# A change to a kernel

A Trainium2 kernel in raw Bass. Each change is traced through the code before it is run; then its result is given, and at the end why.

## The inputs

From the reference program:

~~~python
kernel_name = 'mk_adaln_d2_jaxref_r8_0af8b9'
~~~

The reference program's inputs, by name, type and shape:

~~~text
L0_attn_x: float32 [4, 1024, 128]
L0_attn_qkv_w: float32 [128, 384]
L0_attn_qkv_b: float32 [384]
L0_attn_out_w: float32 [128, 128]
L0_attn_out_b: float32 [128]
L0_attn_proj: float32 [16, 8, 64]
L0_ffn_Wr: float32 [128, 64]
L0_ffn_br: float32 [64]
L0_ffn_Wup: float32 [64, 128, 32]
L0_ffn_bup: float32 [64, 32]
L0_ffn_Wgate: float32 [64, 128, 32]
L0_ffn_bgate: float32 [64, 32]
L0_ffn_Wdown: float32 [64, 32, 128]
L0_ffn_bdown: float32 [64, 128]
L0_c: float32 [4, 128]
L0_wmod: float32 [128, 768]
L1_attn_W_qkv: float32 [384, 128]
L1_attn_W_out: float32 [128, 128]
L1_attn_b_out: float32 [128]
L1_ffn_w_gate: float32 [352, 128]
L1_ffn_w_up: float32 [352, 128]
L1_ffn_w_down: float32 [128, 352]
L1_c: float32 [4, 128]
L1_wmod: float32 [128, 768]
~~~

## The kernel

This version passes the check below. Parts that the changes do not touch are left out, as marked.

~~~python
from contextlib import ExitStack
import concourse.bass as bass
from concourse import mybir
F32 = mybir.dt.float32
F16 = mybir.dt.float16
BF16 = mybir.dt.bfloat16
U32 = mybir.dt.uint32
ALU = mybir.AluOpType
ACT = mybir.ActivationFunctionType
AX = mybir.AxisListType
ds = bass.ds
P = 128
NB = 4
L = 1024
T = NB * L
ST = 512
# ... lines 17 to 26 left out
I_FF = 352
NBLK = [128, 128, 96]
QW = 6 * P + I_FF
# ... lines 30 to 47 left out
def fp4_scales(nc, step, src, n, w):
    sc, rc = w["sc"][:, 0:n // 16], w["rc"][:, 0:n // 16]
    mx = w.get("mx", sc)
    step(nc.vector.tensor_reduce(mx, blocks(src), AX.X, ALU.max, apply_absolute_value=True))
    step(nc.vector.scalar_tensor_tensor(sc, mx, 1.0 / 6.0, w["tiny"][:, 0:n // 16], ALU.mult, ALU.max))
    return nc.vector.reciprocal(rc, sc)
def fp4_divide(nc, src, n, w):
    return nc.vector.scalar_tensor_tensor(blocks(w["xn"][:, 0:n]), blocks(src), 1.0 - 2.0 ** -24,
                                          by_block(w["rc"][:, 0:n // 16]), ALU.mult, ALU.mult)
def fp4_normalise(nc, step, src, n, w):
    step(fp4_scales(nc, step, src, n, w))
    return fp4_divide(nc, src, n, w)
# ... lines 60 to 76 left out
def fp4_quant(nc, step, src, dst, n, w):
    step(fp4_normalise(nc, step, src, n, w))
    step(fp4_grid(nc, step, n, w))
    return fp4_scale(nc, step, dst, n, w)
def program(nc, x, qkv_w, qkv_b, out_w, out_b, proj, Wr, br, Wup, bup, Wgate, bgate, Wdown, bdown,
# ... lines 82 to 86 left out
    with ctx:
# ... lines 88 to 108 left out
        banks = ctx.enter_context(nc.psum_tensor("bank", [P, 8, ST], F32))
        bank = [banks[:, i, :] for i in range(8)]
# ... lines 111 to 116 left out
        tiny = sb("tiny", [P, ST // P * I_FF // 16])
# ... lines 118 to 131 left out
        RS = sb("RS", [P, T // 2])
# ... lines 133 to 144 left out
        wgT, wuT = sb("wgT", [P, I_FF]), sb("wuT", [P, I_FF])
# ... lines 146 to 151 left out
        with ExitStack() as tmp:
# ... lines 153 to 163 left out
            psT, psMod, cen, var = bank[0:2], bank[2], bank[3:6], bank[6:8]
# ... lines 165 to 176 left out
            with nc.allow_non_contiguous_dma("small transposed weights"), nc.Block() as block:
# ... lines 178 to 284 left out
                def _(pe):
                    def columns(u):
                        pe.wait_ge(s_x[u], 32)
                        upto(pe, "xtd", u - 1)
                        for c in range(4):
                            t = nc.tensor.transpose(psT[u % 2][:, c * P:(c + 1) * P], xin[:, u, c, :], ident[:])
# ... lines 291 to 320 left out
                def _(dve):
                    step = Chain(dve, s_["dve"], first=FIRST)
                    def columns(u):
                        upto(dve, "xt", u + 1)
                        nc.vector.tensor_copy(XT[:, cols(u)], psT[u % 2]).then_inc(s_["xtd"], 1)
# ... lines 326 to 401 left out
        class Router:
            def __init__(self, tag, tmp, sem):
# ... lines 404 to 408 left out
                self.mx, self.sm, self.rc = (tb(n, [P, 4]) for n in ("mx", "sm", "rc"))
# ... lines 410 to 481 left out
            def less_maximum(self, dve, ps, u):
# ... lines 483 to 490 left out
                step(nc.vector.tensor_reduce(self.mx[:], lg[:], AX.X, ALU.max))
                nc.vector.tensor_tensor(lg[:], lg[:], self.mx[:].unsqueeze(2).to_broadcast([P, 4, E]),
                                        ALU.subtract).then_inc(self.s["lg"], 1)
            def divide_by_sum(self, dve, u):
                step = Chain(dve, self.s["dve"], u, 4, FIRST + 2)
                ex, rc = self.pr, self.rc
                dve.wait_ge(*self.done(u, "ex"))
                step(nc.vector.tensor_reduce(self.sm[:], ex[:], AX.X, ALU.add))
                step(nc.vector.reciprocal(rc[:], self.sm[:]))
                nc.vector.tensor_tensor(self.pr[:], ex[:], rc[:].unsqueeze(2).to_broadcast([P, 4, E]),
# ... lines 501 to 504 left out
        def causal_attention():
            NCH, NU, HT = T // P, T // ST, P // 2
            with ExitStack() as tmp:
# ... lines 508 to 528 left out
                work |= {k: tb("wq_" + k, [P, QW // 16]) for k in ("sc", "rc")}
# ... lines 530 to 549 left out
                with nc.allow_non_contiguous_dma("small transposed weights"), nc.Block() as block:
# ... lines 551 to 582 left out
                    def _(pe):
# ... lines 584 to 679 left out
                        def by_token(t):
                            pe.wait_ge(s_["Od"], FIRST + t + 1)
                            for g in range(2):
                                m = nc.tensor.transpose(psM[:, g * P:(g + 1) * P], ob[:, g * P:(g + 1) * P], ident[:])
                            m.then_inc(s_["To"], 1)
# ... lines 685 to 731 left out
                        def chunk(t):
# ... lines 733 to 742 left out
                            if t > 0:
                                pe.wait_ge(s_["Sv0"], FIRST + t + 1)
                                by_token(t - 1)
# ... lines 746 to 787 left out
                        by_token(NCH - 1)
# ... lines 789 to 871 left out
                    def _(dve):
# ... lines 873 to 935 left out
                        def weights(t):
# ... lines 937 to 957 left out
                            if t == 2:
                                dve.wait_ge(s_ahead["wq"], n_ahead["wq"])
                                prepare(fp4_scales(nc, prepare, wq_n, n, work))
                            if t == 3:
                                prepare(fp4_divide(nc, wq_n, n, work))
# ... lines 963 to 966 left out
                            if t in (8, 12):
                                i = (8, 12).index(t)
                                dve.wait_ge(s_["gu"], FIRST + 1 + i)
                                nc.vector.tensor_copy((wgT, wuT)[i][:], psX[1][:, 0:I_FF]).then_inc(s_["wqd"], 1)
# ... lines 971 to 1016 left out
        def experts(sem, ug, at, spare, route_done, beside):
            NT, AHEAD, NJ = T // ST, 2, EBLK // 4
# ... lines 1019 to 1021 left out
            hh = [RS[:, i * ST:(i + 1) * ST] for i in range(4)]
# ... lines 1023 to 1025 left out
            s_W, s_hh, s_dn = ([sem(f"ex_{n}{j}") for j in range(4)] for n in ("W", "hh", "dn"))
# ... lines 1027 to 1029 left out
            s_cen, s_sq, s_var, s_ln, s_rs, s_xn, s_h, s_hi, s_lo = (
# ... lines 1031 to 1069 left out
            def on_pe(pe):
                def centre(t):
                    upto(pe, s_x, t + 1)
                    upto(pe, s_xn, t)
# ... lines 1074 to 1078 left out
                def tile(t, j, b, before):
# ... lines 1080 to 1082 left out
                    for k in range(EBLK + AHEAD):
# ... lines 1084 to 1096 left out
                        if k >= AHEAD:
                            n = k - AHEAD
                            upto(pe, s_hh[n % 4], t * 4 + n // 4 + 1)
                            nc.tensor.matmul(psY[j][:, :], Wd[:, n, :], hh[n % 4][:], start=False,
# ... lines 1101 to 1111 left out
            def on_act(act):
                def normal(t, b):
# ... lines 1114 to 1119 left out
                    upto(act, s_xn, t + 1)
# ... lines 1121 to 1130 left out
            def on_dve(dve):
                def normalise(t, b):
                    upto(dve, s_rs, t + 1)
                    upto(dve, s_hi, t)
                    nc.vector.tensor_tensor(xn[:], psC[:, :], rs[:], ALU.mult).then_inc(s_xn, 1)
                    upto(dve, s_xn, t + 1)
# ... lines 1137 to 1144 left out
                def tile(t, j, b, before):
                    cols = ds(t * ST, ST)
                    for k in range(EBLK):
# ... lines 1148 to 1154 left out
                        nc.vector.tensor_tensor(hh[i][:], pg[four % 2][:, i if four % 2 else i // 2 * 3 + i % 2, :], psW[k % 4][:, :],
# ... lines 1156 to 1180 left out
        def route():
# ... lines 1182 to 1184 left out
            AT_LOCAL, AT_HALF, AT_SWAP = 32, 45, 72
            BY_DVE = AT_SWAP + 10
# ... lines 1187 to 1192 left out
            copies = lambda m: puts(min(m, BY_DVE)) + max(m - BY_DVE, 0)
            slot = lambda m: m % EBLK + puts(m % EBLK)
            W = T // 2
            with ExitStack() as tmp:
# ... lines 1197 to 1227 left out
                psU, psG = bank[1:4], bank[4:7]
# ... lines 1229 to 1241 left out
                def gate_taken(eng, m):
                    if m >= BY_DVE or m >= 0 and put_off(m):
# ... lines 1244 to 1312 left out
                def first_loads(sp, i):
                    for j in range(2):
                        for part in range(2):
                            slots = range(AT[j] + (3 - j) * part, AT[j] + (6 - j if part else 3 - j))
                            if i == max(max(n for n in range(kept(ITEMS)) if n % NU_ == k) if k < NU_ else
                                        max(n for n in range(kept(BY_DVE), kept(ITEMS))
                                            if (n - kept(BY_DVE)) % NGT == k - NU_) for k in slots):
# ... lines 1320 to 1324 left out
                with nc.allow_low_precision("counts up to 2048, exact in float16"), nc.Block() as block:
                    @block.gpsimd
                    def _(pool):
# ... lines 1328 to 1348 left out
                        for m in range(BY_DVE, ITEMS):
# ... lines 1350 to 1354 left out
                            nc.gpsimd.tensor_tensor(made[i % NM][:], u[i % NU_][:], g[(i - kept(BY_DVE)) % NGT][:],
# ... lines 1356 to 1358 left out
                    def _(act):
# ... lines 1360 to 1364 left out
                        for m in range(ITEMS):
                            k, n = m % EBLK, m - BY_DVE
# ... lines 1367 to 1371 left out
                            else:
# ... lines 1373 to 1375 left out
                                to_u, to_g = u[i % NU_], g[(i - kept(BY_DVE)) % NGT]
                            nc.scalar.activation(to_u, psU[m % 3][:, :], ACT.Silu, bias=bu[:, k:k + 1],
                                                 scale=1.0 / WS).then_inc(s_u, 1)
                            if n >= 0 or put_off(m):
                                act.wait_ge(s_G, FIRST + m + 1)
                                act.wait_ge(s_u, FIRST + m + 1)
                                if not put_off(m) and kept(m) - kept(BY_DVE) >= NGT:
# ... lines 1383 to 1419 left out
                    def _(pe):
                        rt.centre(pe, bank[0], LAST, 0)
                        rt.variance(pe, bank[7], 0)
                        def up_and_gate(first, last):
                            for m in range(first, last):
# ... lines 1425 to 1428 left out
                                split_mm(nc, psU[m % 3][:, :], Wu[0][:, w], Wu[1][:, w], Hhi[:, cols],
# ... lines 1430 to 1436 left out
                        at = BY_DVE + AHEAD
# ... lines 1438 to 1469 left out
                    def _(dve):
# ... lines 1471 to 1528 left out
                        products(BY_DVE - made_n)
# ... lines 1530 to 1590 left out
                        nc.vector.tensor_scalar(nd[0:E, 1:16], bank[0][0:E, 176:191], -1.0, need[0:E, :], ALU.mult, ALU.add)
                        step(nc.vector.tensor_scalar(nd[0:E, 0:1], need[0:E, :], 1.0, None, ALU.mult))
                        step(nc.vector.tensor_scalar(nd[:], nd[:], 0.0, None, ALU.max))
                        choose(dve, 0)
                        scores(dve, 0)
                        low_parts(dve, 0)
                        route_done(dve, 0)
                        ex_dve(dve)
        def last_layer(H32):
            EPS = 1e-6
            NT, CH = T // ST, ST // P
            with ExitStack() as tmp:
                sem, stand = scoped(tmp)
                def tb(name, shape):
                    return tmp.enter_context(nc.sbuf_tensor("la_" + name, shape, F32))
                qT = tb("qT", [P, T])
                kt = [tb(f"kt{i}", [P, 2, P]) for i in range(4)]
                vt = [tb(f"vt{i}", [P, 2, P + 1]) for i in range(4)]
                kv, kvT, kvo = ([tb(f"{n}{j}", [P, P + 1]) for j in range(2)] for n in ("kv", "kvT", "kvo"))
                dn, rd = tb("dn", [P, CH]), tb("rd", [P, CH])
                at, ot = ([tb(f"{n}{j}", [P, ST]) for j in range(2)] for n in ("at", "ot"))
                sq, rs, xn = (tb(n, [P, ST]) for n in ("sq", "rs", "xn"))
                names = ("one", "kv", "k", "v", "acc", "q", "qd", "kvd", "kT", "kTd", "M", "Md", "nd", "dn", "rd", "at",
                         "t", "ot", "x", "cen", "sq", "var", "ln", "rs", "xn", "h")
                s_ = {n: sem("la_" + n) for n in names}
                psKV, psQ, psA, psN, psS, psT, psC = bank[0:2], bank[2], bank[3], bank[4], bank[5], bank[6], bank[7]
                W = P + 1
                num = [psN[:, c * W:(c + 1) * W] for c in range(CH - 1)] + [psS[:, P:P + W]]
                in_N = psN[:, 0:(CH - 1) * W].rearrange("p (c e) -> p c e", e=W)
                def upto(eng, name, n):
                    if n > 0:
                        eng.wait_ge(s_[name], FIRST + n)
                def order(turn):
                    for b in range(NB):
                        turn(b, b - 1 if b > 0 else None, b - 2 if b > 1 else None)
                def centred(t):
                    return psC if t < NT - 1 else psT
                def squares(t):
                    return sq[:] if t < NT - 1 else at[0][:]
                def roots(t):
                    return rs[:] if t < NT - 1 else at[1][:]
                def ff(name, shape, dt=F32):
                    return tmp.enter_context(nc.sbuf_tensor("ff_" + name, shape, dt))
                hs, xq, xqT = ff("hs", [P, ST]), ff("xq", [P, ST]), ff("xqT", [P, ST])
                sg = [ff(f"sg{i}", [P, I_FF]) for i in range(2)]
                hh, hq = ff("hh", [P, CH * I_FF]), ff("hq", [P, CH * I_FF])
                xo, oo = ff("xo", [P, ST]), ff("ot", [P, CH, P])
                hqT = qT[:, 0:3 * ST].rearrange("p (k t) -> p k t", k=3)
                m_h = qT[:, 3 * ST:3 * ST + CH * I_FF].bitcast(BF16)
                sq_h, mag_h = m_h[:, 0:CH * I_FF], m_h[:, CH * I_FF:2 * CH * I_FF]
                sq_x, mag_x = ff("sq_x", [P, ST], BF16), ff("mag_x", [P, ST], BF16)
                least = ff("least", [P, 1])
                both = {"tiny": tiny, "m": ff("m", [P, ST]), "rc": ff("rc", [P, ST // 16])}
                work_x = [both | {"xn": ff(f"xn{i}", [P, ST]), "sc": ff(f"sc{i}", [P, ST // 16])} for i in range(2)]
                both = {"tiny": tiny, "rc": ff("rc_h", [P, CH * I_FF // 16])}
                work_h = [both | {"xn": ff(f"xn_h{i}", [P, CH * I_FF]), "sc": ff(f"sc_h{i}", [P, CH * I_FF // 16])}
# ... lines 1647 to 1652 stand in the diff
                s_xn, s_hn, s_round, s_pool = (sem("ff_" + n) for n in ("xn", "hn", "round", "pool"))
                s_ax, s_rx, s_sx, s_ah, s_sh, s_zx, s_zh = (sem("ff_" + n) for n in ("ax", "rx", "sx", "ah", "sh", "zx", "zh"))
                BY_DVE = 2
                def till(eng, s, n):
                    if not isinstance(n, int) or n > 0:
                        eng.wait_ge(s, FIRST + n)
                stand(dma=(s_out,))
                with nc.Block() as block:
                    @block.gpsimd
                    def _(pool):
                        for i in range(4):
                            nc.gpsimd.memset(vt[i][:, :, P:P + 1], 1.0).then_inc(s_["one"], 1)
                        nc.gpsimd.memset(least[:], STEP * 85 / 64).then_inc(s_pool, 1)
                        def quantise_x(t):
                            w, n = work_x[t % 2], t - BY_DVE
                            till(pool, s_rx, n + 1)
                            nc.gpsimd.tensor_tensor(w["xn"][:], w["xn"][:], mag_x[:], ALU.subtract).then_inc(s_zx, 1)
                            till(pool, s_zx, n + 1)
                            till(pool, s_T2, t)
                            nc.gpsimd.tensor_tensor(blocks(xq[:]), blocks(w["xn"][:]), by_block(w["sc"][:]),
                                                    ALU.mult).then_inc(s_xq, 1)
                        def quantise_hidden(t):
                            w = work_h[t % 2]
                            till(pool, s_round, t + 1)
                            nc.gpsimd.tensor_tensor(w["xn"][:], w["xn"][:], mag_h, ALU.subtract).then_inc(s_zh, 1)
                            till(pool, s_zh, t + 1)
                            till(pool, s_T3, t * 3)
                            nc.gpsimd.tensor_tensor(blocks(hq[:]), blocks(w["xn"][:]), by_block(w["sc"][:]),
                                                    ALU.mult).then_inc(s_hq, 1)
                        for t in range(NT - 1):
                            if t + 2 < NT:
                                quantise_x(t + 2)
                            quantise_hidden(t)
                    @block.tensor
                    def _(pe):
                        def keys_values(g):
                            upto(pe, "k", g - 1)
                            for i in range(2):
                                tk = slice((2 * g + i) * P, (2 * g + i + 1) * P)
                                m = split_mm(nc, psKV[g % 2][:, i * 256:(i + 1) * 256], Hhi[:, tk], Hlo[:, tk],
                                             W1[0][:, P:3 * P], W1[1][:, P:3 * P])
                            m.then_inc(s_["kv"], 1)
                        def accumulate(g):
                            upto(pe, "k", g + 1)
                            upto(pe, "v", g + 1)
                            if g % 4 == 0:
                                upto(pe, "kvd", g // 4)
                            for i in range(2):
                                m = nc.tensor.matmul(psA[:, 0:P + 1], kt[g % 4][:, i, :], vt[g % 4][:, i, :],
                                                     start=g % 4 == 0 and i == 0, stop=g % 4 == 3 and i == 1)
                            m.then_inc(s_["acc"], 1)
                        def queries(t):
                            upto(pe, "ln", max(0, t - t % 2 - 3 + t % 2))
                            upto(pe, "qd", t)
                            cols = slice(t * ST, (t + 1) * ST)
                            split_mm(nc, psQ, W1[0][:, 0:P], W1[1][:, 0:P], Hhi[:, cols], Hlo[:, cols]).then_inc(s_["q"], 1)
# ... lines 1709 to 1716 left out
                        def products(t):
# ... lines 1718 to 1720 left out
                            upto(pe, "at", t)
                            for c in range(CH):
                                q_c = qT[:, t * ST + c * P:t * ST + (c + 1) * P]
                                m = nc.tensor.matmul(num[c], q_c, kvo[b % 2][:], start=True, stop=True)
                            m.then_inc(s_["nd"], 1)
                        def back(t):
                            upto(pe, "at", t + 1)
                            upto(pe, "ot", t)
                            for c in range(CH):
                                m = nc.tensor.transpose(psT[:, c * P:(c + 1) * P], at[t % 2][:, c * P:(c + 1) * P], ident[:])
                            m.then_inc(s_["t"], 1)
                        def centre(t):
                            upto(pe, "x", t + 1)
                            upto(pe, "xn", t if t < NT - 1 else t - 1)
                            nc.tensor.matmul(centred(t), centre_w[:], XT[:, t * ST:(t + 1) * ST], start=True,
                                             stop=True).then_inc(s_["cen"], 1)
                        def variance(t):
                            upto(pe, "sq", t + 1)
                            upto(pe, "ln", t)
                            upto(pe, "qd", min(NT, t + 4 - t % 2) if t % 2 == 0 else min(NT, t + 4))
                            nc.tensor.matmul(psQ, mean_w[:], squares(t), start=True, stop=True).then_inc(s_["var"], 1)
                        def turn(b, p, pp):
                            if b is not None:
                                keys_values(4 * b)
                            if p is not None:
                                turned(p)
                            if b is not None:
                                queries(2 * b)
                                keys_values(4 * b + 1)
                            if p is not None:
                                projected(p)
                            if pp is not None:
                                centre(2 * pp + 1)
                            if b is not None:
                                accumulate(4 * b)
                            if p is not None:
                                products(2 * p)
                            if pp is not None:
                                variance(2 * pp + 1)
                            if b is not None:
                                keys_values(4 * b + 2)
                                accumulate(4 * b + 1)
                            if p is not None:
                                products(2 * p + 1)
                                back(2 * p)
                            if b is not None:
                                keys_values(4 * b + 3)
                                queries(2 * b + 1)
                                accumulate(4 * b + 2)
                            if p is not None:
                                back(2 * p + 1)
                                centre(2 * p)
                            if b is not None:
                                accumulate(4 * b + 3)
                            if p is not None:
                                variance(2 * p)
                        def by_token(t):
                            till(pe, s_hs, t + 1)
                            till(pe, s_xn, t)
                            for c in range(CH):
                                m = nc.tensor.transpose(psH[:, c * P:(c + 1) * P], hs[:, c * P:(c + 1) * P], ident[:])
                            m.then_inc(s_T1, 1)
                        def quantised_back(t):
                            till(pe, s_xq, t + 1)
                            till(pe, s_e4, t - 3)
                            for c in range(CH):
                                m = nc.tensor.transpose(psX[:, c * P:(c + 1) * P], xq[:, c * P:(c + 1) * P], ident[:])
                            m.then_inc(s_T2, 1)
                        def gate_up(t, c):
                            till(pe, s_e2, t + 1)
                            till(pe, s_m, t * CH + c - 1)
                            x_c = xqT[:, c * P:(c + 1) * P]
                            nc.tensor.matmul(psG[c % 2][:, 0:I_FF], x_c, wgT[:], start=True, stop=True)
                            nc.tensor.matmul(psU[c % 2][:, 0:I_FF], x_c, wuT[:], start=True, stop=True).then_inc(s_GU, 1)
                        def hidden_back(t, k):
                            n, ps = NBLK[k], psY if k == 1 else psT
                            till(pe, s_hq, t + 1)
                            if k == 1:
                                till(pe, s_xo, t)
                            else:
                                upto(pe, "xn", NT)
                                till(pe, s_e3, t * 3 + k - k // 2)
                            for c in range(CH):
                                at = c * I_FF + k * P
                                m = nc.tensor.transpose(ps[0:n, c * P:(c + 1) * P], hq[:, at:at + n], ident[:])
                            m.then_inc(s_T3, 1)
                        def down(t):
                            till(pe, s_e3, t * 3 + 3)
                            till(pe, s_xo, t)
                            for k, n in enumerate(NBLK):
                                m = nc.tensor.matmul(psY[:, :], wdT[0:n, k, :], hqT[0:n, k, :], start=k == 0, stop=k == 2)
                            m.then_inc(s_Y, 1)
                        def out_by_token(t):
                            till(pe, s_e4, t)
                            till(pe, s_xo, t + 1)
                            for c in range(CH):
                                m = nc.tensor.transpose(psX[:, c * P:(c + 1) * P], xo[:, c * P:(c + 1) * P], ident[:])
                            m.then_inc(s_T4, 1)
                        def network_turn(t):
                            if t > 0:
                                for k in range(3):
                                    hidden_back(t - 1, k)
                            if t > 1:
                                out_by_token(t - 2)
                            if t + 1 < NT:
                                gate_up(t + 1, 2)
                                gate_up(t + 1, 3)
                            if t + 2 < NT:
                                quantised_back(t + 2)
                            if t > 0:
                                down(t - 1)
                            if t + 4 < NT:
                                by_token(t + 4)
                            if t + 2 < NT:
                                gate_up(t + 2, 0)
                                gate_up(t + 2, 1)
                            if t == NT:
                                out_by_token(t - 1)
                        def last_turns():
                            p, pp = NB - 1, NB - 2
                            turned(p)
                            upto(pe, "k", 4 * NB)
                            by_token(0)
                            projected(p)
                            centre(2 * pp + 1)
                            products(2 * p)
                            by_token(1)
                            variance(2 * pp + 1)
                            products(2 * p + 1)
                            back(2 * p)
                            quantised_back(0)
                            back(2 * p + 1)
                            upto(pe, "at", NT)
                            gate_up(0, 0)
                            centre(2 * p)
                            centre(2 * p + 1)
                            variance(2 * p)
                            variance(2 * p + 1)
                            upto(pe, "ln", NT)
                            gate_up(0, 1)
                            gate_up(0, 2)
                            gate_up(0, 3)
                            by_token(2)
                            quantised_back(1)
                            gate_up(1, 0)
                            gate_up(1, 1)
                            by_token(3)
                        upto(pe, "one", 4)
                        order(turn)
                        last_turns()
                        for t in range(NT + 1):
                            network_turn(t)
                    @block.scalar
                    def _(act):
                        def values(g):
                            upto(act, "kv", g + 1)
                            upto(act, "acc", g - 3)
                            nc.scalar.copy(vt[g % 4][:, :, 0:P], psKV[g % 2].rearrange(
                                "p (i a e) -> p i a e", i=2, a=2)[:, :, 1, :]).then_inc(s_["v"], 1)
                        def turned(b):
                            upto(act, "kT", b + 1)
                            upto(act, "M", b - 1)
                            nc.scalar.copy(kvT[b % 2][:, 0:P], psS[:, 0:P]).then_inc(s_["kTd"], 1)
                        def gated(t):
                            upto(act, "t", t + 1)
                            upto(act, "x", t - 1)
                            nc.scalar.activation(ot[t % 2][:], psT, ACT.Identity, bias=ga_bo[:, 1, t // 2:t // 2 + 1],
                                                 scale=mod[:, 1, 2, t // 2:t // 2 + 1]).then_inc(s_["ot"], 1)
                        def square(t):
                            upto(act, "cen", t + 1)
                            upto(act, "var", t if t < NT - 1 else t - 1)
                            nc.scalar.activation(squares(t), centred(t), ACT.Square).then_inc(s_["sq"], 1)
                        def inverse_root(t):
                            upto(act, "var", t + 1)
                            upto(act, "xn", t if t < NT - 1 else t - 1)
                            nc.scalar.activation(roots(t), psQ, ACT.Ln, bias=eps_ln[:]).then_inc(s_["ln"], 1)
                            upto(act, "ln", t + 1)
                            nc.scalar.activation(roots(t), roots(t), ACT.Exp, scale=-0.5).then_inc(s_["rs"], 1)
                        def modulated(t):
                            b = t // 2
                            upto(act, "xn", t + 1)
                            nc.scalar.activation(H32[:, t * ST:(t + 1) * ST], xn[:], ACT.Identity,
                                                 bias=mod[:, 1, 3, b:b + 1], scale=mod[:, 1, 4, b:b + 1]).then_inc(s_["h"], 1)
                        def turn(b, p, pp):
                            if b is not None:
                                values(4 * b)
                            if p is not None:
                                turned(p)
                            if pp is not None:
                                modulated(2 * pp)
                            if b is not None:
                                values(4 * b + 1)
                            if pp is not None:
                                square(2 * pp + 1)
                                inverse_root(2 * pp + 1)
                            if b is not None:
                                values(4 * b + 2)
                            if pp is not None:
                                modulated(2 * pp + 1)
                            if p is not None:
                                gated(2 * p)
                            if b is not None:
                                values(4 * b + 3)
                            if p is not None:
                                gated(2 * p + 1)
                                square(2 * p)
                                inverse_root(2 * p)
# ... lines 1928 to 1931 left out
                        def take_x(t):
                            till(act, s_T2, t + 1)
                            till(act, s_GU, t * CH)
                            nc.scalar.copy(xqT[:], psX[:, :]).then_inc(s_e2, 1)
                        def silu(t, c):
                            till(act, s_GU, t * CH + c + 1)
                            till(act, s_m, t * CH + c - 1)
                            nc.scalar.activation(sg[c % 2][:], psG[c % 2][:, 0:I_FF], ACT.Silu).then_inc(s_sg, 1)
                        def take_hidden(t, k):
                            n, ps = NBLK[k], psY if k == 1 else psT
                            till(act, s_Y, t)
                            till(act, s_T3, t * 3 + k + 1)
                            nc.scalar.copy(hqT[0:n, k, :], ps[0:n, :]).then_inc(s_e3, 1)
                        def magnitude_x(t):
                            n = t - BY_DVE
                            till(act, s_xn, t + 1)
                            fp4_square(nc, sq_x[:], work_x[t % 2]["xn"][:]).then_inc(s_sx, 1)
# ... lines 1949 to 1951 left out
                        def magnitude_hidden(t):
                            till(act, s_hn, t + 1)
                            fp4_square(nc, sq_h, work_h[t % 2]["xn"][:]).then_inc(s_sh, 1)
# ... lines 1955 to 2021 left out
                    def _(dve):
# ... lines 2023 to 2034 left out
                            upto(dve, "kT", b - 1)
                            upto(dve, "nd", 2 * b - 2)
                            nc.vector.tensor_copy(kvo[b % 2][:, P:P + 1], psA[:, P:P + 1])
                            nc.vector.tensor_copy(kv[b % 2][:], psA[:, 0:P + 1]).then_inc(s_["kvd"], 1)
                        def projected(b):
                            upto(dve, "M", b + 1)
                            nc.vector.tensor_copy(kvo[b % 2][:, 0:P], psS[:, 0:P]).then_inc(s_["Md"], 1)
                        def divide(t):
                            upto(dve, "nd", t + 1)
                            nc.vector.tensor_scalar(dn[:, 0:CH - 1].unsqueeze(2), in_N[:, :, P:W], WS * WS * EPS, WS,
                                                    ALU.add, ALU.mult)
                            nc.vector.tensor_scalar(dn[:, CH - 1:CH], num[CH - 1][:, P:W], WS * WS * EPS, WS, ALU.add,
                                                    ALU.mult).then_inc(s_["dn"], 1)
                            upto(dve, "dn", t + 1)
                            nc.vector.reciprocal(rd[:], dn[:]).then_inc(s_["rd"], 1)
                            upto(dve, "rd", t + 1)
                            upto(dve, "t", t - 1)
                            nc.vector.tensor_tensor(at[t % 2][:, 0:(CH - 1) * P].rearrange("p (c e) -> p c e", e=P),
                                                    in_N[:, :, 0:P],
                                                    rd[:, 0:CH - 1].unsqueeze(2).to_broadcast([P, CH - 1, P]), ALU.mult)
                            nc.vector.tensor_scalar(at[t % 2][:, (CH - 1) * P:ST], num[CH - 1][:, 0:P],
                                                    rd[:, CH - 1:CH], None, ALU.mult).then_inc(s_["at"], 1)
                        def add_x(t):
                            own = slice(t * ST, (t + 1) * ST)
                            upto(dve, "ot", t + 1)
                            nc.vector.tensor_tensor(XT[:, own], XT[:, own], ot[t % 2][:], ALU.add).then_inc(s_["x"], 1)
                        def normalise(t):
                            upto(dve, "rs", t + 1)
                            upto(dve, "h", t)
                            nc.vector.tensor_tensor(xn[:], centred(t), roots(t), ALU.mult).then_inc(s_["xn"], 1)
                        def turn(b, p, pp):
                            if p is not None:
                                summed(p)
                            if b is not None:
                                keys(4 * b)
                            if pp is not None:
                                normalise(2 * pp)
                            if b is not None:
                                queries(2 * b)
                                keys(4 * b + 1)
                            if p is not None:
                                projected(p)
                                divide(2 * p)
                            if b is not None:
                                keys(4 * b + 2)
                            if pp is not None:
                                normalise(2 * pp + 1)
                            if p is not None:
                                divide(2 * p + 1)
                            if b is not None:
                                keys(4 * b + 3)
                                queries(2 * b + 1)
                            if p is not None:
                                add_x(2 * p)
                                add_x(2 * p + 1)
                        step = Chain(dve, s_dve, first=FIRST)
                        gate = gb_tile[:].rearrange("p b j -> p (b j)")
# ... lines 2092 to 2098 stand in the diff
                            till(dve, s_T2, t)
                            fp4_scale(nc, step, xq[:], ST, work_x[t % 2]).then_inc(s_xq, 1)
                        def round_x(t):
                            till(dve, s_ax, t - BY_DVE + 1)
                            xn = work_x[t % 2]["xn"][:]
                            nc.vector.tensor_tensor(xn, xn, mag_x[:], ALU.add).then_inc(s_rx, 1)
                        def gated(t, c):
                            till(dve, s_hn, t)
                            till(dve, s_sg, t * CH + c + 1)
                            nc.vector.tensor_tensor(hh[:, c * I_FF:(c + 1) * I_FF], sg[c % 2][:],
                                                    psU[c % 2][:, 0:I_FF], ALU.mult).then_inc(s_m, 1)
# ... lines 2110 to 2116 stand in the diff
                        def round_hidden(t):
                            till(dve, s_ah, t + 1)
                            xn = work_h[t % 2]["xn"][:]
                            nc.vector.tensor_tensor(xn, xn, mag_h, ALU.add).then_inc(s_round, 1)
                        def scale_hidden(t):
                            w = work_h[t % 2]
                            till(dve, s_round, t + 1)
                            step(nc.vector.tensor_tensor(w["xn"][:], w["xn"][:], mag_h, ALU.subtract))
                            till(dve, s_T3, t * 3)
                            nc.vector.tensor_tensor(blocks(hq[:]), blocks(w["xn"][:]), by_block(w["sc"][:]),
                                                    ALU.mult).then_inc(s_hq, 1)
                        def add_out(t):
                            till(dve, s_Y, t + 1)
                            till(dve, s_T4, t)
                            upto(dve, "x", t + 1)
                            nc.vector.scalar_tensor_tensor(xo[:], psY[:, :], gate[:, t:t + 1], XT[:, t * ST:(t + 1) * ST],
                                                           ALU.mult, ALU.add).then_inc(s_xo, 1)
                        def network_turn(t):
                            normalise_hidden(t)
                            if t + 2 < NT:
                                round_x(t + 2)
                            if t + 1 < NT:
                                gated(t + 1, 0)
                                gated(t + 1, 1)
                            if t + 3 < NT:
                                normalise_x(t + 3)
                            round_hidden(t)
                            if t + 1 == NT:
                                scale_hidden(t)
                            if t + 1 < NT:
                                gated(t + 1, 2)
                                gated(t + 1, 3)
                            if t > 0:
                                add_out(t - 1)
                            if t + 1 < NT:
                                hidden_scales(t + 1)
                        def last_turns():
                            p, pp = NB - 1, NB - 2
                            summed(p)
                            normalise(2 * pp)
                            normalise_x(0)
                            projected(p)
                            quantise_x(0)
                            divide(2 * p)
                            normalise(2 * pp + 1)
                            divide(2 * p + 1)
                            normalise_x(1)
                            add_x(2 * p)
                            add_x(2 * p + 1)
                            quantise_x(1)
                            normalise(2 * p)
                            normalise(2 * p + 1)
                            for c in range(CH):
                                gated(0, c)
                            hidden_scales(0)
                            normalise_x(2)
                        order(turn)
                        last_turns()
                        for t in range(NT):
                            network_turn(t)
                        add_out(NT - 1)
                    @block.sync
                    def _(sp):
                        for t in range(NT):
                            sp.wait_ge(s_e4, FIRST + t + 1)
                            sp.dma_start(out_t[t * CH:(t + 1) * CH].rearrange("c p d -> p c d"), oo[:]).then_inc(s_out, 16)
                        sp.wait_ge(s_out, 16 + NT * 16)
        causal_attention()
        ahead.close()
        route()
        H32 = sb("H32", [P, T])
        last_layer(H32)
_INS = ['L0_attn_x', 'L0_attn_qkv_w', 'L0_attn_qkv_b', 'L0_attn_out_w', 'L0_attn_out_b', 'L0_attn_proj',
        'L0_ffn_Wr', 'L0_ffn_br', 'L0_ffn_Wup', 'L0_ffn_bup', 'L0_ffn_Wgate', 'L0_ffn_bgate', 'L0_ffn_Wdown',
        'L0_ffn_bdown', 'L0_c', 'L0_wmod', 'L1_attn_W_qkv', 'L1_attn_W_out', 'L1_attn_b_out', 'L1_ffn_w_gate',
        'L1_ffn_w_up', 'L1_ffn_w_down', 'L1_c', 'L1_wmod']
_OUTS = [((NB, L, P), 'float32')]
def kernel(**inputs):
    import numpy as _np
    import concourse.bacc as _bacc
    from concourse import mybir as _mybir
    from concourse.bass_utils import run_bass_kernel_spmd as _run
    nc = _bacc.Bacc("TRN2", target_bir_lowering=False, num_devices=1)
    arrays, args = {}, []
    for name in _INS:
        a = _np.ascontiguousarray(inputs[name])
        arrays[f"in_{name}_dram"] = a
        args.append(nc.dram_tensor(f"in_{name}_dram", a.shape, _mybir.dt.from_np(a.dtype), kind="ExternalInput").ap())
    for i, (shape, dtype) in enumerate(_OUTS):
        dt = _mybir.dt.from_np(_np.dtype(dtype))
        args.append(nc.dram_tensor(f"out_{i}_dram", shape, dt, kind="ExternalOutput").ap())
    program(nc, *args)
    r = _run(nc, [arrays], core_ids=[0])
    return r.results[0]["out_0_dram"]
~~~

## The check

Each version is built for the chip and then run in the instruction-level simulator with its race detector on. The run must end, and the outputs must be finite and agree with the reference within bounds. A version can fail by a data race, a semaphore race, a deadlock, NaN or inf, wrong values, a read of memory that it has not written, or a refusal by the build. The simulator fills memory that was never written with NaN and refuses most reads of bytes that still belong to an earlier tile.

## Change 1, to the kernel above

~~~diff
--- before.py
+++ after.py
@@ -1647,6 +1647,8 @@
                           for i in range(2)]
                 psH, psX, psY = bank[0], bank[1], bank[7]
                 psG, psU = (bank[4], bank[2]), (bank[5], bank[3])
+                most = psU[0][:, I_FF:]
+                mx_x, mx_h = {"mx": most[:, 0:ST // 16]}, {"mx": most[:, ST // 16:ST // 16 + CH * I_FF // 16]}
                 s_hs, s_T1, s_xq, s_T2, s_e2, s_GU, s_sg, s_m, s_T3, s_e3, s_hq, s_Y, s_xo, s_T4, s_e4, s_out, s_dve = (
                     sem("ff_" + n) for n in ("hs", "T1", "xq", "T2", "e2", "GU", "sg", "m", "T3", "e3", "hq", "Y", "xo",
                                              "T4", "e4", "out", "dve"))
@@ -2092,7 +2094,7 @@
                         def normalise_x(t):
                             till(dve, s_T1, t + 1)
                             till(dve, s_xq, t - 1)
-                            fp4_normalise(nc, step, psH[:, :], ST, work_x[t % 2]).then_inc(s_xn, 1)
+                            fp4_normalise(nc, step, psH[:, :], ST, work_x[t % 2] | mx_x).then_inc(s_xn, 1)
                         def quantise_x(t):
                             till(dve, s_xn, t + 1)
                             step(fp4_grid(nc, step, ST, work_x[t % 2]))
@@ -2110,7 +2112,7 @@
                         def hidden_scales(t):
                             till(dve, s_m, t * CH + CH)
                             till(dve, s_hq, t - 1)
-                            step(fp4_scales(nc, step, hh[:], CH * I_FF, work_h[t % 2]))
+                            step(fp4_scales(nc, step, hh[:], CH * I_FF, work_h[t % 2] | mx_h))
                         def normalise_hidden(t):
                             till(dve, s_hq, t - 1)
                             fp4_divide(nc, hh[:], CH * I_FF, work_h[t % 2]).then_inc(s_hn, 1)
~~~

### Trace

1. Hunks.
 - Hunk 1 adds `most = psU[0][:, I_FF:]`. `psU[0]` is `bank[5]`, so this is columns 352..511, 160 fp32. `mx_x` takes most[0:32] (columns 352..383) and `mx_h` takes most[32:120] (columns 384..471).
 - Hunk 2: `normalise_x` passes `work_x[t % 2] | mx_x`.
 - Hunk 3: `hidden_scales` passes `work_h[t % 2] | mx_h`. No semaphore, wait or pool is altered.

2. Shapes. In `fp4_scales`, `mx = w.get("mx", sc)` is not sliced. For x, n = 512 gives 32 blocks and mx_x is 32 wide. For hidden, n = 4*352 = 1408 gives 88 blocks and mx_h is 88 wide. The end, 352+120 = 472, is below 512. Both fit inside the bank.

3. Operand legality. `tensor_reduce` writes fp32 into PSUM from `psH` (PSUM) or `hh` (SBUF), a single tensor input with a 4-byte output. `scalar_tensor_tensor(sc, mx, ..., w["tiny"]...)` has one PSUM tensor input, and `tiny` is SBUF. That is within the one-PSUM-input limit of the Trainium skill's PSUM page. `tiny` has 4*352//16 = 88 columns, enough for either call.

4. Are the bytes written before they are read? The reduce goes through `step(...)` on DVE before the scalar_tensor_tensor, as it did when mx was sc. No other writer names columns 352..471 of bank 5: `gate_up` writes `psU[c % 2][:, 0:I_FF]`, columns 0..351, and `num[3]` is `psS[:, P:P + W]`, columns 128..256. A `start=True` matmul clears bits, not data. The maxima keep their values, which removes NaN and stale-value suspicions as far as bytes go.

5. Who else uses bank 5? In the attention part `psS = bank[5]`; in the printed lines ACT `turned` copies `psS[:, 0:P]`, DVE `projected` and `divide` read it, and PE `products` writes `num[3]`. In the network part PE `gate_up` with even c writes it and DVE `gated` with even c reads it. The Trainium skill's PSUM page says two engines in one bank and quadrant collide even at disjoint columns, so the order must hold per bank, not per byte.

6. First use, `normalise_x(0)`. It waits on `s_T1` >= 1 and follows `normalise(2 * pp)`. ACT `turned(3)` waits on kT and reads bank 5 into kvT. PE issues `turned(p)`, waits on k, then runs `by_token(0)` and `projected(p)`. No printed wait in `by_token` or `normalise_x` names kTd, so DVE's write of columns 352..383 is not held behind the ACT copy. PE's `projected` body is left out (lines 1709 to 1716), so its exact wait cannot be quoted. This place is suspicious; a fully printed pair is needed.

7. Hidden path, t = 0. DVE in `last_turns` runs `gated(0, 0..3)`, which brings s_m to 4, then `hidden_scales(0)`. That waits on s_m >= 4 and writes, then reads, bank 5 columns 384..471. PE runs `gate_up(0, 3)`, `by_token(2)`, `quantised_back(1)`, `gate_up(1, 0)`. The last waits on `s_e2` >= 2 and on `s_m` >= 1*4+0-1 = 3, then writes `psU[0]`, bank 5.

8. Can anything put `gate_up(1, 0)` behind `hidden_scales(0)`? s_m = 3 is reached at `gated(0, 2)`, before the scales. s_e2 = 2 needs T2 >= 2 and s_GU >= 4. T2 = 2 needs xq = 2 from `quantise_x(1)`, which is earlier on DVE. `by_token(2)` needs s_xn >= 2, from `normalise_x(1)`, also earlier. Nothing points to the scales. In reverse, `hidden_scales(0)` waits on s_m and `till(dve, s_hq, -1)`, which is no wait, so it is not held behind `gate_up(1, 0)` either. The pair is unordered both ways.

9. Middle trip, t = 3. DVE: `gated(4, 2)`, `gated(4, 3)`, `add_out(2)`, `hidden_scales(4)`. PE `gate_up(5, 0)` waits on s_m >= 19, given by `gated(4, 2)`, while `hidden_scales(4)` follows s_m = 20. `down(2)` and `by_token(7)` add waits on work before the scales. It is unordered again. At the last trip, `hidden_scales(7)` has no later `gate_up`, so it is clean.

10. `normalise_x(1)` against `gate_up(0, 0)`: PE waits on `upto(pe, "at", NT)`, met by `divide(2 * p + 1)`, which precedes `normalise_x(1)` on DVE. e2 = 1 comes from `quantise_x(0)`. No line orders this pair either. Before the change the even `gate_up`s needed only s_m, because `gated` was the sole DVE reader of the bank in this phase.

11. Other outcomes. No wait was added, so no deadlock arises, and semaphore counts are unchanged. The bytes are disjoint, so wrong values are unlikely. What remains is an engine conflict on bank 5 between TensorE writes and VectorE accesses, on all 128 partitions and recurring every turn. The forecast is a PSUM bank race; the doubt is whether the detector compares whole banks for disjoint columns.

Verdict before the run: it fails with a data race (chance of passing: 20 in 100).

### Result

The version failed with a data race.

~~~text
PsumBankConflict: PSUM bank conflict (core 0): DVE WRITE(bank) and the earlier PE WRITE(bank) both use PSUM bank 5, partitions 0-31, and nothing orders them: the earlier instruction is PE instruction #5944 and engine DVE is only synchronized with PE instructions through #5943.
Prior Instruction I-12793 :  PE Matmult wait:S[la_kTd]>=5 out=[dt.float32@bank_set+2560:[[4096, 128], [1, 128]]] in=[dt.float32@Wo1_set:[[128, 128], [1, 128]], dt.float32@la_kvT1_set:[[129, 128], [1, 128]]] start_tensor_calc=True stop_tensor_calc=True tile_size=(128, 128) tile_position=(0, 0)  update:S[la_M]++1
Current Instruction I-13922 : DVE TensorReduce wait:S[ff_T1]>=2 out=[dt.float32@bank_set+2912:[[4096, 128], [1, 32]]] in=[dt.float32@bank_set:[[4096, 128], [16, 32], [1, 16]]] op=AluOpType.max axis=AxisListType.X apply_absolute_value=True  update:S[ff_dve]++1
~~~

## Trying a fix

Step 6 suspected `normalise_x(0)` but argued from the ACT copy; the message names PE's matmul incrementing `la_M`, likely `projected(3)`. DVE instruction I-13922 waits only for `ff_T1` >= 2, hence `by_token(0)`, PE #5943; #5944 follows it into bank 5. Hunk 2's reduce into columns 352..383 set this off. Steps 7 to 10 give further unordered pairs, and `normalise_x(t + 3)` meets `gate_up(t + 1, 2)`, whose `s_m` wait ends at `gated(t + 1, 0)`. A repair must order every DVE use of bank 5 both ways. After `divide(2 * p)`, `normalise_x(0)` lies between `products(2 * p)` and `by_token(1)`, which waits for `s_xn`. The even `gate_up`s need waits on `s_xn` and `s_hn`. Every bank is occupied, so another bank also needs ordering.

~~~diff
--- before.py
+++ after.py
@@ -1792,4 +1792,8 @@
                             till(pe, s_e2, t + 1)
                             till(pe, s_m, t * CH + c - 1)
+                            if c == 0:
+                                till(pe, s_hn, t)
+                            if c == 2 and t > 0:
+                                till(pe, s_xn, min(NT, t + 3))
                             x_c = xqT[:, c * P:(c + 1) * P]
                             nc.tensor.matmul(psG[c % 2][:, 0:I_FF], x_c, wgT[:], start=True, stop=True)
@@ -1854,4 +1858,5 @@
                             back(2 * p + 1)
                             upto(pe, "at", NT)
+                            till(pe, s_xn, 2)
                             gate_up(0, 0)
                             centre(2 * p)
@@ -2157,8 +2162,8 @@
                             summed(p)
                             normalise(2 * pp)
+                            projected(p)
+                            divide(2 * p)
                             normalise_x(0)
-                            projected(p)
                             quantise_x(0)
-                            divide(2 * p)
                             normalise(2 * pp + 1)
                             divide(2 * p + 1)
~~~

The `nd` wait puts `normalise_x(0)` behind `products(2 * p)`; `by_token(1)` holds back the next product. `s_xn` >= 2 protects `gate_up(0, 0)`, `s_hn` >= t puts `gate_up(t, 0)` behind `hidden_scales(t - 1)`, and `s_xn` covers `gate_up(t, 2)`. Each counted event depends on earlier PE work, so no printed cycle appears. The doubt is ACT's left-out order, which could make a new wait deadlock; existing `s_m` waits make that unlikely. Chance of passing: 85 in 100.

The patched version passed the check.

The pass bears out the moved `normalise_x(0)` and the new waits together; no hunk was tested alone, no left-out ACT order is shown, and the patched version was not run on a chip. It cures the fault and keeps the maxima in bank 5. Given up is overlap: `normalise_x(0)` now follows `divide(2 * p)`, and for t > 0 `gate_up(t, 0)` waits for `normalise_hidden(t - 1)`, one instruction past the scales, or at t = 1 past `normalise_x(2)` as well. That the named matmul is `projected(3)` is inferred from the message and from its place after `by_token(0)`, since its body is left out.

## Why change 1 failed

The rule comes from the Trainium skill's PSUM page: accesses of two engines to one bank and quadrant must be ordered, whatever the columns. Before the change the maxima fell back to `sc` in SBUF, so neither `normalise_x` nor `hidden_scales` touched bank 5.

The fault could also show on a chip: that page measured `PSUM_COLLISION` and mostly dropped VectorE writes when accesses overlap.

The trace in hindsight. The forecast was right. Step 5 decided it, by holding order per bank; step 6 found the reported reduce.

Step 4, "No other writer names columns 352..471 of bank 5", is too broad: it is argued for the last layer alone, and `route()` also takes bank 5 in `psG = bank[4:7]`.

Step 6 overreaches with "so DVE's write of columns 352..383 is not held behind the ACT copy": `by_token` waits on `s_hs`, whose producer is left out.

Step 10, "the even `gate_up`s needed only s_m", is false: for `gate_up(0, 0)` the s_m count is -1, no wait, and `upto(pe, "at", NT)` protects `divide`'s reads.

Step 11, "recurring every turn", is false: turn 6 holds `hidden_scales(7)`, which step 9 wrongly puts at the last trip but rightly finds clean, and turn 7 has none.

The result settles the doubt about disjoint columns. The pairs of steps 7 to 10 were not reported, and that nothing ordered them rests partly on ACT's order and on the producer of `s_hs`, which are left out; the patched version orders them, and also `normalise_x(t + 3)` against `gate_up(t + 1, 2)`, a pair that the trace missed.

To carry over. When scratch moves from SBUF into spare columns of a PSUM bank, list every other engine's access to the whole bank in the quadrants used, earlier phases included, and find what orders each against the new write and read.
